# A change to a kernel

A Trainium2 kernel in raw Bass. Each change is traced through the code before it is run; then its result is given, and at the end why.

## The inputs

The reference program's inputs, by name, type and shape:

~~~text
x: float32 [8, 256, 256]
ctx_2048: float32 [8, 64, 256]
mask_BxS2_ik0: int32 [8, 64]
mask_BxS2_bf1: bool [8, 64]
L0_xattn_Wq: float32 [256, 256]
L0_xattn_bq: float32 [256]
L0_xattn_Wk: float32 [256, 256]
L0_xattn_bk: float32 [256]
L0_xattn_Wv: float32 [256, 256]
L0_xattn_bv: float32 [256]
L0_xattn_Wo: float32 [256, 256]
L0_xattn_bo: float32 [256]
L0_xattn_ln_gamma: float32 [256]
L0_xattn_ln_beta: float32 [256]
L0_xattn_residual_scale: float32 []
L0_ffn_gate_weight: float32 [128, 256]
L0_ffn_gate_up_proj: float32 [48, 192, 256]
L0_ffn_down_proj: float32 [48, 256, 96]
L0_ffn_old_to_new: int32 [128]
L1_xattn_Wq: float32 [256, 256]
L1_xattn_Wk: float32 [256, 64]
L1_xattn_Wv: float32 [256, 64]
L1_xattn_Wo: float32 [256, 256]
L1_ffn_router_gate: float32 [8, 256]
L1_ffn_expert_gate_up: float32 [8, 256, 256]
L1_ffn_expert_down: float32 [8, 128, 256]
~~~

## The kernel

This version passes the check below. Parts that the changes do not touch are left out, as marked.

~~~python
from contextlib import ExitStack
import concourse.bass as bass
import numpy as np
from concourse import mybir
F32, BF16, F32R = mybir.dt.float32, mybir.dt.bfloat16, mybir.dt.float32r
I32, U32, U8 = mybir.dt.int32, mybir.dt.uint32, mybir.dt.uint8
ALU = mybir.AluOpType
ACT = mybir.ActivationFunctionType
AX = mybir.AxisListType
P = 128
BATCH, SEQ, D = 8, 256, 256
CTX = 64
HEADS, DH = 16, 16
TOKENS = BATCH * SEQ
KC = D // P
ST = SEQ // P
# ... lines 17 to 25 left out
E1, INTER1 = 8, 128
# ... lines 27 to 34 left out
def constants():
# ... lines 36 to 46 left out
    c[:, C_E8:C_E8 + E1] = np.arange(E1)
# ... lines 48 to 67 left out
def at_least(eng, sem, value):
    if not isinstance(value, int) or value > 0:
        eng.wait_ge(sem, value)
def build(nc, t, out):
    with ExitStack() as ctx:
# ... lines 73 to 80 left out
        def hold(eng, s, value):
            if isinstance(value, int):
# ... lines 83 to 90 left out
        out_v = out.rearrange("(b j p) d -> b p j d", j=ST, p=P)
# ... lines 92 to 138 left out
        delta = sb("delta", [P, ST, D])
# ... lines 140 to 191 left out
        gu1_low = [v.rearrange("p (k s i) -> p k s i", k=KC, s=2)
                   for v in [late_r[:, HALF * ST * D + NE * e:HALF * ST * D + NE * e + NE] for e in range(E1 - 2)]
                   + [y_a_r[:, NE * e:NE * e + NE] for e in range(2)]]
        down1_low = [xb[:, D * e:D * e + D] for xb in (xb_a_r, xb_b_r) for e in range(E1 // 2)]
        gu1, gu1_high = (h[:].rearrange("p j q c e -> p (j q c e)").bitcast(F32)[:, 0:E1 * NE]
                         .rearrange("p (e k s i) -> p e k s i", e=E1, k=KC, s=2) for h in (hit, hit_r))
        down1, down1_high = (h[:].rearrange("p q c e -> p (q c e)").bitcast(F32)[:, 0:E1 * D]
                             .rearrange("p (e d) -> p e d", e=E1) for h in (place, place_r))
        weight_parts = [(gu1[:, e], gu1_high[:, e], gu1_low[e]) for e in range(E1)] \
            + [(down1[:, e], down1_high[:, e], down1_low[e]) for e in range(E1)]
        late_parts = weight_parts[E1 - 2:E1]
        early_parts = weight_parts[:E1 - 2] + weight_parts[E1:]
        gate1 = sb("gate1", [P, KC, E1])
# ... lines 205 to 215 left out
        logit1 = sb("logit1", [P, ST, E1])
# ... lines 217 to 219 left out
        chosen = sb("chosen", [P, 2, ST, E1])
        chosen_w = sb("chosen_w", [P, 2, ST, E1])
        share_c = sb("share_c", [P, ST, E1])
# ... lines 223 to 225 left out
        o_rows = delta
        banks = [ctx.enter_context(nc.psum_tensor(f"bank{k}", [P, 512], F32)) for k in range(8)]
        S = {}
        for n in ("ctx_in", "cst_in", "kv_w_in", "q_w_in", "bias_in", "route_in", "l1_w_in", "x_in", "zero_out",
# ... lines 230 to 240 left out
                  "gu0_mm", "silu0_set", "act0_set", "y_mm", "yv_set", "ya_set", "gate1_in", "bias_q_in",
                  "bias1_in", "mask1_in", "mask_u_in", "mask_b_set", "e1_w_in", "sum_in0", "sum_in1", "x2_set",
                  "k1_set", "s1_mm", "great_set", "sub_set", "soft_set", "soft_T", "softT_set", "x3_set", "h1_T",
                  "hT1_set", "hTr_set", "hT1h_set", "whigh_set", "wlow_set", "wparts_set", "act1h_set", "act1l_set",
                  "l1_mm", "logit1_set", "top1_set", "index1_set", "gap_set", "egap_set", "wsum_set", "w0_set",
                  "w1_set", "chosen_set", "chosen_w_set", "share_set", "gu1_mm", "silu1_set", "act1_set",
                  "down1_mm", "acc_set", "o_out"):
            S[n] = sem(n)
        block = ctx.enter_context(nc.Block())
        @block.sync
        def _(sp):
            sp.dma_start(cT[:], t["ctxT"]).then_inc(S["ctx_in"], 16)
            sp.dma_start(wk0[:], t["wk0"]).then_inc(S["kv_w_in"], 16)
            sp.dma_start(wv0[:], t["wv0"]).then_inc(S["kv_w_in"], 16)
            sp.dma_start(cst[:], t["cst"]).then_inc(S["cst_in"], 16)
            sp.dma_start(x_all[:, 0:ST, :], x_v[0]).then_inc(S["x_in"], 16)
            for n, v in ((wq0, "wq0"), (wo0, "wo0"), (gate0, "gate0")):
                sp.dma_start(n[:], t[v]).then_inc(S["q_w_in"], 16)
            sp.wait_ge(S["x_in"], 16)
            with sp.Fori(1, BATCH) as b:
                sp.dma_start(x_all[:, bass.ds(ST * b, ST), :], x_v[b]).then_inc(S["x_in"], 16)
                sp.wait_ge(S["x_in"], 16 * b + 16)
                sp.sem_inc(held, 1)
            for n, v in ((wq1, "wq1"), (wk1n, "wk1"), (wv1, "wv1"), (wo1, "wo1")):
                sp.dma_start(n[:], t[v]).then_inc(S["l1_w_in"], 16)
            sp.wait_ge(S["place_set"], 1)
            sp.dma_start(rows_d[TOKENS:PADROWS, :], zrow[:]).then_inc(S["zero_out"], 16)
            for k in range(2):
                sp.dma_start(sums_d[k][TOKENS:PADROWS, :], zrow[:, 0:D]).then_inc(S["zero_out"], 16)
            for k in range(TOKENS // P):
                sp.dma_start(sums_d[1][P * k:P * k + P, :], zrow[:, 0:D]).then_inc(S["zero_out"], 16)
            def store_x1(b):
                at_least(sp, S["x1_set"], 2 * b + 2)
                sp.dma_start(sums_v[0][b], x_all[:, bass.ds(ST * b, ST), :]).then_inc(S["x1_out"], 16)
                at_least(sp, S["h_set"], 2 * b + 2)
                sp.dma_start(rows_v[b][:, :, 0:D], h_rows[:]).then_inc(S["h_out"], 16)
            def store_w(b):
                at_least(sp, S["w_set"], 2 * b + 2)
                sp.dma_start(rows_v[b][:, :, D:ROW], w_rows[:]).then_inc(S["w_out"], 16)
            def load_w0(i, h):
                q = TURN * i + h
                at_least(sp, S["gu0_mm"], 2 * (q - TURN + 1))
                sp.dma_start(gu0[h], t["gu0"][q]).then_inc(S[f"w0_ld{h}"], 16)
                at_least(sp, S["y_mm"], 2 * (q - TURN + 1))
                sp.dma_start(down0[h], t["down0"][q]).then_inc(S[f"w0_ld{h}"], 16)
            load_w0(0, 0)
            load_w0(0, 1)
            store_x1(0)
            with sp.Fori(0, BATCH - 1) as i:
                store_x1(i + 1)
                store_w(i)
            store_w(BATCH - 1)
            sp.wait_ge(S["x1_out"], 16 * BATCH)
            sp.wait_ge(S["h_set"], 2 * BATCH)
            load_w0(0, 2)
            def load_w1(e):
                sp.dma_start(gu1[:, e], t["gu1"][:, e]).then_inc(S["e1_w_in"], 16)
                sp.dma_start(down1[:, e], t["down1"][:, e]).then_inc(S["e1_w_in"], 16)
            sp.wait_ge(S["route_done"], 1)
            sp.wait_ge(S["slot_mm"], BATCH)
            sp.wait_ge(S["pv_mm"], 2 * BATCH)
            for h in range(TURN):
                load_w0(1, h)
                if h:
                    load_w1(h - 1)
            sp.dma_start(bias_k[1:7], t["bias_k"][:, None, :].broadcast_to([6, BATCH, HEADS * CTX]))\
                .then_inc(S["bias1_in"], 16)
            for i in range(2, QG // TURN):
                for h in range(TURN):
                    load_w0(i, h)
                    load_w1(TURN * (i - 2) + h + 2)
            sp.wait_ge(S["scatter0"], 16 * NEW // 2)
            sp.wait_ge(S["scatter1"], 16 * NEW // 2)
            sp.wait_ge(S["y_mm"], 2 * QG)
            def load_x(b, half):
                n = b + HALF * half
                sp.dma_start(x_all[:, bass.ds(ST * n, ST), :], sums_v[0][n]).then_inc(S["sum_in0"], 16)
                if half:
                    hold(sp, S["x2_set"], b + 1)
                sp.dma_start(x_add[:, bass.ds(ST * b, ST), :], sums_v[1][n]).then_inc(S["sum_in1"], 16)
# ... lines 321 to 326 stand in the diff
                with sp.Fori(0, HALF) as b:
# ... lines 328 to 334 stand in the diff
            pool.memset(zrow[:], 0.0).then_inc(S["place_set"], 1)
            pool.memset(lo[:], float(np.exp(-50.0))).then_inc(S["half_set"], 1)
            pool.wait_ge(S["ctx_in"], 16)
            cv = cT[:].rearrange("p k (b c) -> p (k b) c", c=CTX)
            dv = cdup[:].rearrange("p k b a c -> p (k b) a c")
            for a in range(2):
                pool.tensor_copy(dv[:, :, a, :], cv).then_inc(S["cdup_set"], 1)
            for v in v_blk:
                pool.memset(v[:], 0.0).then_inc(S["vblk_zero"], 1)
            pool.memset(slots[:], 0.0).then_inc(S["place_set"], 1)
            pool.memset(slot_b[:], 0.0).then_inc(S["place_set"], 1)
            pool.memset(selsum[:], 0.0).then_inc(S["place_set"], 1)
            pool.memset(ones_b[:], 1.0).then_inc(S["place_set"], 1)
            def rstd(b, mv_set, mv, ve, ve_set, out_, out_set):
                hold(pool, mv_set, 2 * b + 2)
                pool.tensor_scalar(ve[:], mv[:, :, 1], EPS, None, ALU.add).then_inc(ve_set, 1)
                at_least(pool, ve_set, b + 1)
                pool.tensor_tensor(out_[:], ve[:], half[:], ALU.pow).then_inc(out_set, 1)
            def a_rstd(b):
                rstd(b, S["mv_a_set"], mv_a, ve_a, S["ve_a_set"], rstd_a, S["rstd_a_set"])
            def a_keys(b):
                hold(pool, S["s_mm"], 8 * b)
                src = kT[0].rearrange("p m (b c) -> p m b c", c=CTX)
                for a in range(2):
                    head = cst[:, C_HEAD2 + a:C_HEAD2 + a + 1, None].broadcast_to([P, KC, CTX])
                    pool.tensor_tensor(k_blk[:, :, a, :], src[:, :, b, :], head, ALU.mult).then_inc(S["k_set"], 1)
            def b_beta(b):
                hold(pool, S["x1_set"], 2 * b)
                for j in range(ST):
                    pool.tensor_tensor(xbeta[:, j, :], x_all[:, ST * b + j, :], beta[:], ALU.add)\
                        .then_inc(S["xbeta_set"], 1)
            def b_rstd(b):
                hold(pool, S["mv_d_set"], 2 * b + 2)
                pool.tensor_scalar(ve_d[:], mv_d[:, :, 1], rs2[:, 0:1], EPS, ALU.mult, ALU.add)\
                    .then_inc(S["ve_d_set"], 1)
                at_least(pool, S["ve_d_set"], b + 1)
                pool.tensor_tensor(ve_d[:], ve_d[:], half[:], ALU.pow).then_inc(S["pow_d_set"], 1)
                hold(pool, S["pow_d_set"], b + 1)
                pool.tensor_scalar(rstd_d[:], ve_d[:], rs[:, 0:1], None, ALU.mult).then_inc(S["rstd_d_set"], 1)
            def b_rstd2(b):
                rstd(b, S["mv_h_set"], mv_h, ve_h, S["ve_h_set"], rstd_h, S["rstd_h_set"])
            def c_place(part):
                n = QG // 3
                pool.iota(place[:, n * part:n * part + n], [[0, n], [1, CAP], [0, EPG]], base=0, channel_multiplier=0,
                          allow_small_or_imprecise_dtypes=True).then_inc(S["place_set"], 1)
            def body(b, stages=range(5)):
                if 2 in stages:
                    b_rstd2(b - 2)
                if 0 in stages:
                    a_rstd(b)
                    a_keys(b)
                if isinstance(b, int) and b < 3:
                    c_place(b)
                if 1 in stages:
                    b_beta(b - 1)
                    b_rstd(b - 1)
            pool.wait_ge(S["kT_set"], 2)
            pool.wait_ge(S["rs_set"], 2)
            pool.wait_ge(S["half_set"], 2)
            for b in range(0, 5):
                body(b, range(b + 1))
            with pool.Fori(5, BATCH) as b:
                body(b)
            for b in range(BATCH, BATCH + 4):
                body(b, range(b - BATCH + 1, 5))
            pool.wait_ge(S["l1_w_in"], 64)
            wn = wk1n[:].rearrange("p k (g d) -> p (k g) d", d=DH)
            we = wk1[:].rearrange("p k (g h d) -> p (k g) h d", g=GROUPS, d=DH)
            for h in range(HEADS // GROUPS):
                pool.tensor_copy(we[:, :, h, :], wn).then_inc(S["wk1_set"], 1)
            def fetch(i, h, experts):
                q = TURN * i + h
                hold(pool, S["take_set"], q + 1)
                hold(pool, S["xb_T"], q - TURN + 1)
                hold(pool, S["wpick_set"], q - TURN + 1)
                for e in experts:
                    pool.indirect_dma_start(xb[h][:, e, :], None, rows_d,
                                            bass.IndirectOffsetOnAxis(ap=take[h][:, e:e + 1], axis=0))\
                        .then_inc(S[f"gather{h}"], 16)
            def add(i, h, experts):
# ... lines 415 to 436 left out
            with pool.Fori(1, QG // TURN - 1) as i:
# ... lines 438 to 457 left out
            def d1_low(b, e):
                hold(pool, S["act1h_set"], E1 * b + e + 1)
                hold(pool, S["down1_mm"], E1 * b + e - 1)
# ... lines 461 to 481 left out
            with pool.Fori(5, BATCH) as b:
# ... lines 483 to 486 left out
        def _(act):
# ... lines 488 to 567 left out
            with act.Fori(5, BATCH) as b:
# ... lines 569 to 607 left out
            with act.Fori(1, QG // TURN - 1) as i:
# ... lines 609 to 642 left out
            def d1_silu(b, e):
                at_least(act, S["gu1_mm"], E1 * b + e + 1)
                at_least(act, S["act1_set"], E1 * b + e - 1)
# ... lines 646 to 681 left out
            with act.Fori(5, BATCH) as b:
# ... lines 683 to 686 left out
        def _(pe):
# ... lines 688 to 780 left out
            def c_pos(b):
# ... lines 782 to 784 left out
                if not (isinstance(b, int) and b == BATCH - 1):
# ... lines 786 to 852 left out
            with pe.Fori(5, BATCH) as b:
# ... lines 854 to 915 left out
            with pe.Fori(1, QG // TURN - 1) as i:
# ... lines 917 to 967 left out
            def b1_T2(b):
                at_least(pe, S["att_set"], ST * (BATCH + b) + ST)
                if not (isinstance(b, int) and b == BATCH - 1):
# ... lines 971 to 989 left out
            def c1_l(b):
                at_least(pe, S["hTr_set"], b + 1)
                for j in range(ST):
                    for k in range(KC):
                        mm = pe.matmul(banks[3][:, E1 * j:E1 * j + E1], hTr[:, k, P * j:P * j + P], gate1[:, k, :],
                                       start=k == 0, stop=k == KC - 1)
                mm.then_inc(S["l1_mm"], 1)
            def d1_gu(b, e):
                at_least(pe, S["act1_set"], E1 * b + e - 1)
# ... lines 999 to 1006 left out
            def d1_down(b, e):
                at_least(pe, S["act1l_set"], E1 * b + e + 1)
                at_least(pe, S["acc_set"], E1 * b + e)
# ... lines 1010 to 1077 left out
            with pe.Fori(5, BATCH) as b:
# ... lines 1079 to 1082 left out
        def _(dve):
# ... lines 1084 to 1110 left out
            for c in range(4):
                dve.wait_ge(S["v_mm"], c + 1)
                for a in range(2):
# ... lines 1114 to 1116 left out
                    for e in range(2):
                        ins = dve.tensor_tensor(v_blk[0][h, 2 * c + e, :, a, 0:DH], src[:, e, :, a, :],
                                                bias[:, :, a, :], ALU.add)
                    ins.then_inc(S["v_set"], 1)
# ... lines 1121 to 1130 left out
            def a_norm(b):
                at_least(dve, S["rstd_a_set"], b + 1)
                at_least(dve, S["hs_T"], b)
                for j in range(ST):
                    ins = dve.tensor_scalar(hs[:, j, :], x_all[:, ST * b + j, :], mv_a[:, j, 0:1], rstd_a[:, j:j + 1],
                                            ALU.subtract, ALU.mult)
                ins.then_inc(S["hs_set"], 1)
            def b_clip(b, j):
                at_least(dve, S["exp_set"], 4 * b + j + 1)
                v = prob[:, j].rearrange("p m s -> p (m s)")
                dve.tensor_scalar(v, v, hi[:, b:b + 1] if isinstance(b, int) else hi[:, bass.ds(b, 1)], lo[:, 0:1],
# ... lines 1142 to 1200 left out
            def c_sel(b):
# ... lines 1202 to 1206 left out
                if not isinstance(b, int) or b > 0:
# ... lines 1208 to 1242 left out
            def d_slots(b):
# ... lines 1244 to 1248 left out
                col = cst[0:CAP, C_B256 + b:C_B256 + b + 1] if isinstance(b, int) else cst[0:CAP, bass.ds(C_B256 + b, 1)]
# ... lines 1250 to 1295 left out
            with dve.Fori(5, BATCH) as b:
# ... lines 1297 to 1312 left out
            def group(q):
                return slot_i[:, EPG * q:EPG * q + EPG] if isinstance(q, int) else slot_i[:, bass.ds(EPG * q, EPG)]
# ... lines 1315 to 1327 left out
            def x0_T(i, h):
# ... lines 1329 to 1332 left out
                wgt = xb[h][:, :, D + EPG * q:D + EPG * q + EPG] if isinstance(q, int) else \
# ... lines 1334 to 1341 left out
                if not isinstance(q, int) or q + TURN < QG:
# ... lines 1343 to 1370 left out
            with dve.Fori(1, QG // TURN - 1) as i:
# ... lines 1372 to 1398 left out
                dve.tensor_tensor(att[:, j, :].rearrange("p (h d) -> p h d", d=DH), src[:, :, 0:DH],
                                  r[:, :, None].broadcast_to([P, HEADS, DH]), ALU.mult).then_inc(S["att_set"], 1)
            def b1_x3(b):
                at_least(dve, S["o_mm"], BATCH + b + 1)
                x = x_all[:, bass.ds(ST * b, ST), :]
                dve.tensor_tensor(x, x, banks[0][:, :].rearrange("p (j d) -> p j d", d=D), ALU.add)\
                    .then_inc(S["x3_set"], 1)
                hold(dve, S["x3_set"], b + 1)
                for j in range(ST):
                    dve.bn_stats(stat6_h[:, j, :], x_all[:, ST * b + j, :]).then_inc(S["stat_h"], 1)
                hold(dve, S["stat_h"], 2 * (BATCH + b) + 2)
                for j in range(ST):
                    dve.bn_aggr(mv_h[:, j, :], stat6_h[:, j, :]).then_inc(S["mv_h_set"], 1)
            def b1_h(b):
                at_least(dve, S["rstd_h_set"], BATCH + b + 1)
                at_least(dve, S["h1_T"], b)
                for j in range(ST):
                    dve.tensor_scalar(h_rows[:, j, :], x_all[:, ST * b + j, :], mv_h[:, j, 0:1], rstd_h[:, j:j + 1],
                                      ALU.subtract, ALU.mult).then_inc(S["h_set"], 1)
            def c1_top(b):
                at_least(dve, S["l1_mm"], b + 1)
                dve.tensor_copy(logit1[:].rearrange("p j e -> p (j e)"), banks[3][:, 0:ST * E1])\
                    .then_inc(S["logit1_set"], 1)
                hold(dve, S["logit1_set"], b + 1)
                for j in range(ST):
                    dve.max(top1[:, j, :], logit1[:, j, :]).then_inc(S["top1_set"], 1)
                hold(dve, S["top1_set"], 2 * b + 2)
                for j in range(ST):
                    dve.max_index(index1[:, j, :], top1[:, j, :], logit1[:, j, :]).then_inc(S["index1_set"], 1)
                dve.tensor_tensor(gap[:], top1[:, :, 1], top1[:, :, 0], ALU.subtract).then_inc(S["gap_set"], 1)
                at_least(dve, S["index1_set"], 2 * b + 2)
                for n in range(2):
                    dve.tensor_tensor(chosen[:, n], index1[:, :, n:n + 1].broadcast_to([P, ST, E1]),
                                      cst[:, None, C_E8:C_E8 + E1].broadcast_to([P, ST, E1]), ALU.is_equal)\
                        .then_inc(S["chosen_set"], 1)
            def c1_share(b):
                at_least(dve, S["egap_set"], b + 1)
                dve.tensor_scalar(wsum[:], egap[:], 1.0, None, ALU.add).then_inc(S["wsum_set"], 1)
                at_least(dve, S["wsum_set"], b + 1)
                dve.reciprocal(wpair[:, 0, :], wsum[:]).then_inc(S["w0_set"], 1)
                at_least(dve, S["w0_set"], b + 1)
                dve.tensor_tensor(wpair[:, 1, :], wpair[:, 0, :], egap[:], ALU.mult).then_inc(S["w1_set"], 1)
                at_least(dve, S["w1_set"], b + 1)
                at_least(dve, S["chosen_set"], 2 * b + 2)
                for n in range(2):
                    dve.tensor_tensor(chosen_w[:, n], chosen[:, n], wpair[:, n, :, None].broadcast_to([P, ST, E1]),
                                      ALU.mult).then_inc(S["chosen_w_set"], 1)
                at_least(dve, S["chosen_w_set"], 2 * b + 2)
                at_least(dve, S["acc_set"], E1 * b)
                dve.tensor_tensor(share_c[:], chosen_w[:, 0], chosen_w[:, 1], ALU.add).then_inc(S["share_set"], 1)
            def a1_norm(b):
                at_least(dve, S["rstd_a_set"], BATCH + b + 1)
                at_least(dve, S["hs_T"], BATCH + b)
                for j in range(ST):
                    ins = dve.tensor_scalar(hs[:, j, :], x_all[:, ST * b + j, :], mv_a[:, j, 0:1], rstd_a[:, j:j + 1],
                                            ALU.subtract, ALU.mult)
                ins.then_inc(S["hs_set"], 1)
            def d1_hT(b):
                at_least(dve, S["hTr_set"], b + 1)
                at_least(dve, S["gu1_mm"], E1 * b)
                dve.tensor_copy(hT1[:].bitcast(F32R), hTr[:])\
                    .then_inc(S["hT1h_set"], 1)
                at_least(dve, S["hT1h_set"], b + 1)
                dve.tensor_tensor(hT1_low[:].bitcast(F32R), hTr[:], hT1[:], ALU.subtract).then_inc(S["hT1_set"], 1)
            def d1_mul(b, e):
                at_least(dve, S["silu1_set"], E1 * b + e + 1)
                at_least(dve, S["act1l_set"], E1 * b + e - 1)
                dve.tensor_tensor(act1[e % 2][:], silu1[e % 2][:], banks[5 + e % 2][:, SEQ:2 * SEQ], ALU.mult)\
                    .then_inc(S["act1_set"], 1)
                at_least(dve, S["act1_set"], E1 * b + e + 1)
                at_least(dve, S["down1_mm"], E1 * b + e - 1)
                dve.tensor_copy(act1_high[e % 2][:].bitcast(F32R), act1[e % 2][:])\
                    .then_inc(S["act1h_set"], 1)
            def d1_acc(b, e):
                at_least(dve, S["down1_mm"], E1 * b + e + 1)
                at_least(dve, S["acc_set"], E1 * b + e)
                if e == 0:
                    at_least(dve, S["share_set"], b + 1)
                    at_least(dve, S["o_out"], 16 * b)
                for j in range(ST):
# ... lines 1479 to 1484 stand in the diff
                    high = dve.tensor_copy(low.bitcast(F32R), w)
                high.then_inc(S["whigh_set"], 1)
                at_least(dve, S["whigh_set"], 2 if parts is late_parts else 1)
                for w, _, low in parts:
                    rest = dve.tensor_tensor(low.bitcast(F32R), w, low, ALU.subtract)
                rest.then_inc(S["wlow_set"], 1)
                at_least(dve, S["wlow_set"], 2 if parts is late_parts else 1)
                for w, w_high, _ in parts:
                    cut = dve.tensor_copy(w_high.bitcast(F32R), w)
                cut.then_inc(S["wparts_set"], 1)
            def layer1(b, stages=range(5)):
                if 2 in stages:
                    b1_max(b - 2, 0)
                if 3 in stages:
                    c1_top(b - 3)
                if 2 in stages:
                    b1_max(b - 2, 1)
                if 4 in stages:
                    d1_acc(b - 4, 7)
                if 2 in stages:
                    b1_max(b - 2, 2)
                    b1_max(b - 2, 3)
                if 3 in stages:
                    c1_share(b - 3)
                if 0 in stages:
                    a1_stat(b)
                if 3 in stages:
                    d1_mul(b - 3, 0)
                    d1_mul(b - 3, 1)
                if 2 in stages:
                    b1_att(b - 2, 0)
                if 3 in stages:
                    d1_acc(b - 3, 0)
                if 0 in stages:
                    a1_norm(b)
                if 3 in stages:
                    d1_mul(b - 3, 2)
                    d1_acc(b - 3, 1)
                    d1_mul(b - 3, 3)
                if 2 in stages:
                    b1_att(b - 2, 1)
                if 3 in stages:
                    d1_acc(b - 3, 2)
                    d1_mul(b - 3, 4)
                    d1_acc(b - 3, 3)
                    d1_mul(b - 3, 5)
                    d1_acc(b - 3, 4)
                if 2 in stages:
                    b1_x3(b - 2)
                if 3 in stages:
                    d1_mul(b - 3, 6)
                    d1_acc(b - 3, 5)
                if 2 in stages:
                    b1_h(b - 2)
                if 3 in stages:
                    d1_mul(b - 3, 7)
                    d1_acc(b - 3, 6)
                if 2 in stages:
                    d1_hT(b - 2)
            dve.wait_ge(S["e1_w_in"], 2 * 16 * E1)
            dve.wait_ge(S["y_mm"], 2 * QG)
            weights_cut(early_parts)
            for b in range(0, 5):
                layer1(b, range(b + 1))
                if b == 0:
                    dve.wait_ge(S["scatter0"], 16 * NEW // 2)
                    dve.wait_ge(S["scatter1"], 16 * NEW // 2)
                    weights_cut(late_parts)
            with dve.Fori(5, BATCH) as b:
                layer1(b)
            for b in range(BATCH, BATCH + 4):
                layer1(b, range(b - BATCH + 1, 5))
def laid_out(i):
    def chunks(w):
        return np.ascontiguousarray(w.reshape(-1, P, w.shape[-1]).transpose(1, 0, 2))
    def dup(m):
        return np.ascontiguousarray(np.concatenate([m.T, m.T], 0))
    left, rows = position_bias()
    return {
        "x": i["x"].reshape(TOKENS, D),
# ... lines 1565 to 1580 left out
        "gu1": np.ascontiguousarray(i["L1_ffn_expert_gate_up"].reshape(E1, KC, P, INTER1, 2).transpose(2, 0, 1, 4, 3)),
# ... lines 1582 to 1594 left out
~~~

## The check

Each version is built for the chip and then run in the instruction-level simulator with its race detector on. The run must end, and the outputs must be finite and agree with the reference within bounds. A version can fail by a data race, a semaphore race, a deadlock, NaN or inf, wrong values, a read of memory that it has not written, or a refusal by the build. The simulator fills memory that was never written with NaN and refuses most reads of bytes that still belong to an earlier tile.

## Change 1, to the kernel above

~~~diff
--- before.py
+++ after.py
@@ -321,6 +321,11 @@
                 hold(sp, S["sum_in0"], 16 * n + 16)
                 hold(sp, S["sum_in1"], 16 * n + 16)
             def store(b):
+                if isinstance(b, int) and b == BATCH - 1:
+                    for j in range(ST):
+                        sp.wait_ge(S["acc_set"], E1 * b + E1 + j)
+                        sp.dma_start(out_v[b][:, j, :], o_rows[:, j, :]).then_inc(S["o_out"], 16)
+                    return
                 at_least(sp, S["acc_set"], E1 * b + E1)
                 sp.dma_start(out_v[b], o_rows[:]).then_inc(S["o_out"], 16)
             for half in range(2):
@@ -328,7 +333,7 @@
                     load_x(b, half)
             with sp.Fori(0, BATCH) as b:
                 store(b)
-            sp.wait_ge(S["o_out"], 16 * BATCH)
+            sp.wait_ge(S["o_out"], 16 * (BATCH - 1 + ST))
         @block.gpsimd
         def _(pool):
             pool.memset(half[:], -0.5).then_inc(S["half_set"], 1)
@@ -1479,6 +1484,8 @@
                     before = x_all[:, ST * b + j, :] if e == 0 else o_rows[:, j, :]
                     ins = dve.scalar_tensor_tensor(o_rows[:, j, :], banks[7][:, D * j:D * j + D], share_c[:, j, e:e + 1],
                                                    before, ALU.mult, ALU.add)
+                    if j == 0 and isinstance(b, int) and (b, e) == (BATCH - 1, E1 - 1):
+                        ins.then_inc(S["acc_set"], 1)
                 ins.then_inc(S["acc_set"], 1)
             def weights_cut(parts):
                 for w, _, low in parts:
~~~

### Trace

1. The diff, hunk by hunk.
   - `store(b)` on the sync queue gains a branch for an integer `b == BATCH - 1`: two DMAs, one per `j`, waiting on `acc_set` at `E1 * b + E1 + j` (64, then 65). Each adds 16 to `o_out`.
   - The closing sync wait goes from `16 * BATCH` = 128 to `16 * (BATCH - 1 + ST)` = 16 * 9 = 144 on `o_out`.
   - `d1_acc` on VectorE gains an extra `acc_set` increment on the `j == 0` instruction when `(b, e) == (7, 7)`. Buffers are `o_rows` (an alias of `delta`, [128, 2, 256]), `banks[7]` and `share_c`.

2. Is the VectorE branch reached? The last loop is `for b in range(BATCH, BATCH + 4): layer1(b, range(b - BATCH + 1, 5))`, a Python range, so `b` is an integer. At `b` = 11 the stages are `range(4, 5)`, and stage 4 calls `d1_acc(b - 4, 7)`, which is `d1_acc(7, 7)`. The condition holds and the extra increment is emitted. In `with dve.Fori(5, BATCH) as b`, stage 4 covers batches 1 to 3 with a loop value, where the branch is correctly silent. The branch fires exactly once.

3. `acc_set` counts. Each earlier `d1_acc(b, e)` adds one on the `j` = 1 instruction. After `d1_acc(0, 0)` the value is 1; after `d1_acc(3, 7)` it is 32; after `d1_acc(7, 6)` it is 63. In `d1_acc(7, 7)` the `j` = 0 instruction now raises it to 64 and the `j` = 1 instruction raises it to 65. So 64 no longer means that both halves of `o_rows` are written; it means that only `o_rows[:, 0, :]` is.

4. Do the other printed waiters on `acc_set` suffer? `d1_acc` waits for `E1 * b + e`, at most 63, before the new increment. `d1_down` on TensorE waits for the same amount, also at most 63. `c1_share` waits for at most 56. None of them uses 64, so these close.

5. Is the new store branch reached? The caller is unchanged: `with sp.Fori(0, BATCH) as b: store(b)`. This is the queue's runtime loop. Its body is written once with a loop value, just as other helpers in the file test `isinstance(b, int)` to tell the Python calls from `Fori` calls. No separate `store(BATCH - 1)` call stands after the loop. So `isinstance(b, int)` is false, the per-`j` DMAs are never emitted, and every trip takes the old path.

6. The old path by trip.
   - Trip 0 waits for `acc_set >= 8`, the completion of `d1_acc(0, 7)`, and stores both rows.
   - Trip 3 waits for 32, likewise still after a `j` = 1 increment.
   - Trip 7 waits for 64, then issues `sp.dma_start(out_v[b], o_rows[:])`, which reads both `j` halves.

   By step 3 the value 64 comes from the `j` = 0 instruction. The `j` = 1 instruction, with its write to `o_rows[:, 1, :]`, comes after that increment and raises 65, which trip 7 does not await.

7. Is something else ordering that read behind the write? The sync engine and VectorE are independent processors that meet only at semaphores, as the Trainium skill's architecture overview says. The DMA's latency makes a late read likely, but latency is not an order. The only wait in `store` is the one at 64. The DMA's read of `o_rows[:, 1, :]` and VectorE's write of it are unordered: a data race on SBUF. The `o_out` wait at `e == 0` guards only the next batch's overwrite and there is none after batch 7.

8. The closing wait. Eight trips each add 16 to `o_out`: 16, 32, ..., 64 after trip 3, 128 after trip 7. The two-DMA path that would have brought 144 is not emitted. `sp.wait_ge(S["o_out"], 16 * (BATCH - 1 + ST))` therefore wants 144 and sees 128 for ever. That is a certain hang, but it lies after trip 7's DMA in the sync queue.

9. Operand legality: the added increment sits on an existing `scalar_tensor_tensor` with unchanged operands, and the `j` = 1 instruction carries its own separate increment. `acc_set` increments printed here all come from VectorE, in increasing order, so no competing increment meets a wait.

10. Weighing: two faults follow from the store loop never passing an integer. The missing order between trip 7's read and the `j` = 1 write exists on every schedule and is met at that DMA; the hang at 144 is also certain but comes only after the transfers complete. The forecast is a data race on `o_rows[:, 1, :]`, reported first, with the endless `o_out` wait behind it should the detector not stop there.

Verdict before the run: it fails with a data race (chance of passing: 2 in 100).

### Result

The version failed with a data race.

~~~text
RaceCondition: Single-core race (core 0)
READ(delta) without proper synchronization with prior op WRITE(delta) which is DVE instruction #1178, but this READ is only synchronized with DVE instructions through #1177. The current op is SDMA packets on HWDGE queue of SP (qSPDynamicHW) engines 0,1,2,3,4,5,6,7,8,9,10,11,12,13,14,15 (#126 on engine 0).
Prior Instruction I-7490 : DVE TensorScalarPtr out=[dt.float32@delta_set+256:[[512, 128], [1, 256]]] in=[dt.float32@bank7_set+256:[[512, 128], [1, 256]], dt.float32@share_c_set+15:[[16, 128], [1, 1]], dt.float32@delta_set+256:[[512, 128], [1, 256]]] op0=AluOpType.mult reverse0=False op1=AluOpType.add reverse1=False apply_transpose=False is_tensor_scalar_addr=False is_scalar_tensor_tensor=True is_tensor_tensor_scan=False negate_second_output=False  update:S[acc_set]++1
Current Instruction I-315 :  SP DMACopy out=[dt.float32@out_set:R[SP_tmp_313][[256, 128], [32768, 2], [1, 256]], R64[SP_bcreg1_lo:SP_bcreg1_hi]] in=[dt.float32@delta_set:[[512, 128], [256, 2], [1, 256]], R64[SP_bcreg1_lo:SP_bcreg1_hi]] queue=qSPDynamicHW mode=Copy oob_is_err=True cce_op=AluOpType.bypass single_packet=False ant_dge_precooked=True  update:S[o_out]+=16
~~~

## Trying a fix

Steps 5 to 7 found it: instruction #1178, I-7490, is the `j == 1` write at `delta` offset 256. I-315 is the loop's whole-`delta` DMA, ordered only through #1177, which raises `acc_set` to 64. Batch 7 needs a Python call, which also cures step 8's hang.

~~~diff
--- before.py
+++ after.py
@@ -332,6 +332,7 @@
                 with sp.Fori(0, HALF) as b:
                     load_x(b, half)
-            with sp.Fori(0, BATCH) as b:
+            with sp.Fori(0, BATCH - 1) as b:
                 store(b)
+            store(BATCH - 1)
             sp.wait_ge(S["o_out"], 16 * (BATCH - 1 + ST))
         @block.gpsimd
~~~

`store(BATCH - 1)` now passes the integer 7, so row 0 leaves at `acc_set` 64 and row 1 at 65, each after its own write. Seven looped DMAs and two peeled ones bring `o_out` to 9 * 16 = 144, as the closing wait wants; the wait for 112 in `d1_acc(7, 0)` still counts batches 0 to 6. The remaining risk is the new wait between two VectorE increments, which one queue raises in order. Chance of passing: 94 in 100.

The patched version passed the check.

The run confirms the peeled call: the race is gone and the closing wait for 144 is met; the patched version was not run on a chip. The patch cures the fault, adds no order beyond the change's own waits and gives up no part of the change. A Python `range(BATCH)` loop around `store` would serve too, at the price of unrolling every trip.

## Why change 1 failed

A wait for an increment on a compute instruction covers that engine's compute writes up to that instruction, and nothing later.

In the kernel before the change, the one `acc_set` increment of each `d1_acc` call sat on the `j == 1` instruction, so the single wait in `store` covered both halves.

A chip has the same missing order: the architecture page says engines synchronize only through semaphores, and unsynced access to the same memory is a real hazard. Wrong rows there are possible; not run.

The trace in hindsight. Steps 5 to 7 decided it, and they hold. Step 5 rested on how `Fori` yields its value, which the code's own `isinstance` tests support and I-315's register-held output offset (`R[SP_tmp_313]`) bears out.

The second fault, the closing wait that step 8 foresaw, was not reached in the failing run. The patched version does not have it: 7 loop trips give 112 and the two split stores add 32, making 144.

To carry over. When a helper gains a branch on `isinstance(b, int)`, check each caller for whether it passes a Python integer or a `Fori` value, and that both sides of a changed semaphore count take the matching branch.
